# A whole recommender forward pass in raw Bass: index clamping and gathers, bottom MLP, feature projection, pairwise dots, and top MLP, synchronised by hand over five engines

A Trainium2 kernel in raw Bass, reviewed for correctness before it was run.

## The reference

~~~python
import numpy as np
import jax
import jax.numpy as jnp
def _softmax(x, axis=-1):
    return jax.nn.softmax(x, axis=axis)
def _gelu(x):
    return jax.nn.gelu(x, approximate=True)
def _silu(x):
    return jax.nn.silu(x)
def _sigmoid(x):
    return jax.nn.sigmoid(x)
def _layernorm(x, axis=-1, eps=1e-05):
    m = jnp.mean(x, axis=axis, keepdims=True)
    v = jnp.var(x, axis=axis, keepdims=True)
    return (x - m) / jnp.sqrt(v + eps)
def _scatter_add(tgt, idx, src, axis=0):
    return tgt.at[idx].add(src)
def _segment_sum(src, seg, n):
    return jax.ops.segment_sum(src, seg, n)
kernel_name = 'mk_rec_standalone_d1_rec_r8_c0e6f3'
def setup_inputs(seed: int=0):
    np.random.seed(seed)
    _w = jnp.asarray
    def _rec_inputs():
        import jax
        import jax.numpy as jnp
        _rk = jax.random.key(seed)
        r_num = -0.000520686 + 1.00062 * jax.random.normal(jax.random.fold_in(_rk, 1), (512, 256), jnp.float32)
        r_cat = jnp.stack([jax.random.randint(jax.random.fold_in(jax.random.fold_in(_rk, 2), 0), (512,), 19, 199963, jnp.int32), jax.random.randint(jax.random.fold_in(jax.random.fold_in(_rk, 2), 1), (512,), 7, 199982, jnp.int32), jax.random.randint(jax.random.fold_in(jax.random.fold_in(_rk, 2), 2), (512,), 0, 199989, jnp.int32), jax.random.randint(jax.random.fold_in(jax.random.fold_in(_rk, 2), 3), (512,), 43, 199994, jnp.int32), jax.random.randint(jax.random.fold_in(jax.random.fold_in(_rk, 2), 4), (512,), 20, 24999, jnp.int32), jax.random.randint(jax.random.fold_in(jax.random.fold_in(_rk, 2), 5), (512,), 12, 199986, jnp.int32), jax.random.randint(jax.random.fold_in(jax.random.fold_in(_rk, 2), 6), (512,), 2, 199999, jnp.int32), jax.random.randint(jax.random.fold_in(jax.random.fold_in(_rk, 2), 7), (512,), 35, 199995, jnp.int32), jax.random.randint(jax.random.fold_in(jax.random.fold_in(_rk, 2), 8), (512,), 4, 199954, jnp.int32), jax.random.randint(jax.random.fold_in(jax.random.fold_in(_rk, 2), 9), (512,), 3, 199986, jnp.int32), jax.random.randint(jax.random.fold_in(jax.random.fold_in(_rk, 2), 10), (512,), 15, 24997, jnp.int32), jax.random.randint(jax.random.fold_in(jax.random.fold_in(_rk, 2), 11), (512,), 15, 199973, jnp.int32), jax.random.randint(jax.random.fold_in(jax.random.fold_in(_rk, 2), 12), (512,), 12, 199989, jnp.int32), jax.random.randint(jax.random.fold_in(jax.random.fold_in(_rk, 2), 13), (512,), 59, 199989, jnp.int32), jax.random.randint(jax.random.fold_in(jax.random.fold_in(_rk, 2), 14), (512,), 2, 199959, jnp.int32), jax.random.randint(jax.random.fold_in(jax.random.fold_in(_rk, 2), 15), (512,), 23, 199981, jnp.int32), jax.random.randint(jax.random.fold_in(jax.random.fold_in(_rk, 2), 16), (512,), 0, 199998, jnp.int32), jax.random.randint(jax.random.fold_in(jax.random.fold_in(_rk, 2), 17), (512,), 13, 199983, jnp.int32), jax.random.randint(jax.random.fold_in(jax.random.fold_in(_rk, 2), 18), (512,), 48, 199980, jnp.int32), jax.random.randint(jax.random.fold_in(jax.random.fold_in(_rk, 2), 19), (512,), 18, 199993, jnp.int32), jax.random.randint(jax.random.fold_in(jax.random.fold_in(_rk, 2), 20), (512,), 0, 199995, jnp.int32), jax.random.randint(jax.random.fold_in(jax.random.fold_in(_rk, 2), 21), (512,), 1, 199990, jnp.int32), jax.random.randint(jax.random.fold_in(jax.random.fold_in(_rk, 2), 22), (512,), 25, 24998, jnp.int32), jax.random.randint(jax.random.fold_in(jax.random.fold_in(_rk, 2), 23), (512,), 4, 199965, jnp.int32), jax.random.randint(jax.random.fold_in(jax.random.fold_in(_rk, 2), 24), (512,), 6, 199998, jnp.int32), jax.random.randint(jax.random.fold_in(jax.random.fold_in(_rk, 2), 25), (512,), 2, 199972, jnp.int32)], axis=1)
        return (r_num, r_cat)
    r_num, r_cat = _rec_inputs()
    def _L0_rec_setup():
        import jax, jax.numpy as jnp
        import numpy as np
        B = 1024
        NUM = 256
        F = 26
        V = 25000
        E = 64
        P = 128
        BOT = [NUM, 512, 256, 128]
        N = F + 1
        _TRIU = np.triu_indices(N, k=1)
        INTER = len(_TRIU[0])
        TOP = [NUM + INTER, 512, 256, 1]
        def _leaky(x):
            return jnp.where(x > 0, x, 0.01 * x)
        def _mlp_params(key, dims, scale=0.02):
            out = []
            for i, (a, b) in enumerate(zip(dims[:-1], dims[1:])):
                k = jax.random.fold_in(key, i)
                out.append((jax.random.normal(k, (a, b), dtype=jnp.float32) * scale, jnp.zeros((b,), dtype=jnp.float32)))
            return out
        def _forward(num, cat, tables, proj_w, proj_b, bot, top):
            x = num
            for w, b in bot:
                x = _leaky(x @ w + b)
            emb = jax.vmap(lambda t, i: t[i], in_axes=(0, 1))(tables, cat)
            sp = jnp.einsum('fbe,fep->fbp', emb, proj_w) + proj_b[:, None, :]
            feats = jnp.concatenate([x[None], sp], axis=0).transpose(1, 0, 2)
            dots = jnp.einsum('bne,bme->bnm', feats, feats)
            inter = dots[:, _TRIU[0], _TRIU[1]]
            out = jnp.concatenate([inter, num], axis=1)
            for w, b in top[:-1]:
                out = _leaky(out @ w + b)
            w, b = top[-1]
            out = jax.nn.sigmoid(out @ w + b)
            return out.squeeze(1)
        key = jax.random.key(seed)
        k = jax.random.split(key, 6)
        num = jax.random.normal(k[0], (B, NUM), dtype=jnp.float32)
        cat = jax.random.randint(k[1], (B, F), 0, V)
        tables = jax.random.normal(k[2], (F, V, E), dtype=jnp.float32) * 0.02
        proj_w = jax.random.normal(k[3], (F, E, P), dtype=jnp.float32) * 0.02
        proj_b = jnp.zeros((F, P), dtype=jnp.float32)
        bot = _mlp_params(k[4], BOT)
        top = _mlp_params(k[5], TOP)
        d = dict(num=num, cat=cat, tables=tables, proj_w=proj_w, proj_b=proj_b)
        for i, (w, b) in enumerate(bot):
            d[f'bot_w{i}'] = w
            d[f'bot_b{i}'] = b
        for i, (w, b) in enumerate(top):
            d[f'top_w{i}'] = w
            d[f'top_b{i}'] = b
        return d
    _L0_rec_all = _L0_rec_setup()
    _L0_rec_in = {k: v for k, v in _L0_rec_all.items() if k in ('tables', 'proj_w', 'proj_b', 'bot_w0', 'bot_b0', 'bot_w1', 'bot_b1', 'bot_w2', 'bot_b2', 'top_w0', 'top_b0', 'top_w1', 'top_b1', 'top_w2', 'top_b2')}
    del _L0_rec_all
    return {'r_num': r_num, 'r_cat': r_cat, 'L0_rec_tables': _L0_rec_in['tables'], 'L0_rec_proj_w': _L0_rec_in['proj_w'], 'L0_rec_proj_b': _L0_rec_in['proj_b'], 'L0_rec_bot_w0': _L0_rec_in['bot_w0'], 'L0_rec_bot_b0': _L0_rec_in['bot_b0'], 'L0_rec_bot_w1': _L0_rec_in['bot_w1'], 'L0_rec_bot_b1': _L0_rec_in['bot_b1'], 'L0_rec_bot_w2': _L0_rec_in['bot_w2'], 'L0_rec_bot_b2': _L0_rec_in['bot_b2'], 'L0_rec_top_w0': _L0_rec_in['top_w0'], 'L0_rec_top_b0': _L0_rec_in['top_b0'], 'L0_rec_top_w1': _L0_rec_in['top_w1'], 'L0_rec_top_b1': _L0_rec_in['top_b1'], 'L0_rec_top_w2': _L0_rec_in['top_w2'], 'L0_rec_top_b2': _L0_rec_in['top_b2']}
def reference(r_num, r_cat, L0_rec_tables, L0_rec_proj_w, L0_rec_proj_b, L0_rec_bot_w0, L0_rec_bot_b0, L0_rec_bot_w1, L0_rec_bot_b1, L0_rec_bot_w2, L0_rec_bot_b2, L0_rec_top_w0, L0_rec_top_b0, L0_rec_top_w1, L0_rec_top_b1, L0_rec_top_w2, L0_rec_top_b2):
    import jax
    import jax.numpy as jnp
    def _L0_rec_ref(num, cat, tables, proj_w, proj_b, bot_w0, bot_b0, bot_w1, bot_b1, bot_w2, bot_b2, top_w0, top_b0, top_w1, top_b1, top_w2, top_b2):
        import jax, jax.numpy as jnp
        import numpy as np
        B = 1024
        NUM = 256
        F = 26
        V = 25000
        E = 64
        P = 128
        BOT = [NUM, 512, 256, 128]
        N = F + 1
        _TRIU = np.triu_indices(N, k=1)
        INTER = len(_TRIU[0])
        TOP = [NUM + INTER, 512, 256, 1]
        def _leaky(x):
            return jnp.where(x > 0, x, 0.01 * x)
        def _mlp_params(key, dims, scale=0.02):
            out = []
            for i, (a, b) in enumerate(zip(dims[:-1], dims[1:])):
                k = jax.random.fold_in(key, i)
                out.append((jax.random.normal(k, (a, b), dtype=jnp.float32) * scale, jnp.zeros((b,), dtype=jnp.float32)))
            return out
        def _forward(num, cat, tables, proj_w, proj_b, bot, top):
            x = num
            for w, b in bot:
                x = _leaky(x @ w + b)
            emb = jax.vmap(lambda t, i: t[i], in_axes=(0, 1))(tables, cat)
            sp = jnp.einsum('fbe,fep->fbp', emb, proj_w) + proj_b[:, None, :]
            feats = jnp.concatenate([x[None], sp], axis=0).transpose(1, 0, 2)
            dots = jnp.einsum('bne,bme->bnm', feats, feats)
            inter = dots[:, _TRIU[0], _TRIU[1]]
            out = jnp.concatenate([inter, num], axis=1)
            for w, b in top[:-1]:
                out = _leaky(out @ w + b)
            w, b = top[-1]
            out = jax.nn.sigmoid(out @ w + b)
            return out.squeeze(1)
        bot = [(bot_w0, bot_b0), (bot_w1, bot_b1), (bot_w2, bot_b2)]
        top = [(top_w0, top_b0), (top_w1, top_b1), (top_w2, top_b2)]
        return _forward(num, cat, tables, proj_w, proj_b, bot, top)
    y = _L0_rec_ref(r_num, r_cat, L0_rec_tables, L0_rec_proj_w, L0_rec_proj_b, L0_rec_bot_w0, L0_rec_bot_b0, L0_rec_bot_w1, L0_rec_bot_b1, L0_rec_bot_w2, L0_rec_bot_b2, L0_rec_top_w0, L0_rec_top_b0, L0_rec_top_w1, L0_rec_top_b1, L0_rec_top_w2, L0_rec_top_b2)
    return y
_drawn_inputs = setup_inputs
def setup_inputs(seed=0):
    import zlib
    import numpy as np
    out = dict(_drawn_inputs(seed))
    spreads = {'L0_rec_proj_b': (0.0, 0.8),
     'L0_rec_bot_b0': (0.0, 0.8),
     'L0_rec_bot_b1': (0.0, 0.8),
     'L0_rec_bot_b2': (0.0, 0.8),
     'L0_rec_top_b0': (0.0, 2.0),
     'L0_rec_top_b1': (0.0, 2.0)}
    factors = {'r_num': 6.123,
     'L0_rec_tables': 8.0,
     'L0_rec_proj_w': 8.0,
     'L0_rec_bot_w0': 8.0,
     'L0_rec_bot_w1': 8.0,
     'L0_rec_bot_w2': 8.0,
     'L0_rec_top_w0': 5.958,
     'L0_rec_top_w1': 5.481,
     'L0_rec_top_w2': 3.76}
    for name, (base, spread) in spreads.items():
        noise = np.random.default_rng([zlib.crc32(name.encode()), seed]).standard_normal(out[name].shape)
        drawn = base * np.exp(spread * noise) if base else spread * noise
        out[name] = jnp.asarray(drawn.astype(out[name].dtype))
    for name, factor in factors.items():
        out[name] = (out[name] * factor).astype(out[name].dtype)
    return out
~~~

## The kernel

A first version; none has passed the check yet.

The kernel computes the full model for 512 samples in four tiles of 128. Embedding rows are gathered by GpSimd, transposed and projected in pairs against zero-padded weights, and packed into 32-slot feature buffers, so that one matmul yields the pairwise dots of four samples. The diagonal blocks are copied out by VectorE and ScalarE and moved by DMA into a partition-major layout for the top MLP. The next tile's gathers, transposes and projections are interleaved with the dots and top MLP of the previous tile, with every hand-over carried by a counted semaphore.

~~~python
import concourse.bass as bass
from concourse import mybir
from contextlib import ExitStack
def recommender_kernel(
    nc: bass.Bass,
    r_num: bass.AP,
    r_cat: bass.AP,
    tables: bass.AP,
    proj_w: bass.AP,
    proj_b: bass.AP,
    bot_w0: bass.AP,
    bot_b0: bass.AP,
    bot_w1: bass.AP,
    bot_b1: bass.AP,
    bot_w2: bass.AP,
    bot_b2: bass.AP,
    top_w0: bass.AP,
    top_b0: bass.AP,
    top_w1: bass.AP,
    top_b1: bass.AP,
    top_w2: bass.AP,
    top_b2: bass.AP,
    out: bass.AP,
):
    fp32 = mybir.dt.float32
    i32 = mybir.dt.int32
    u32 = mybir.dt.uint32
    ALU = mybir.AluOpType
    ACT = mybir.ActivationFunctionType
    P = 128
    BATCH, NUM = r_num.shape
    NF, VOCAB, EMB = tables.shape
    TILES = BATCH // P
    PAIRS = NF // 2
    FEATS = NF + 1
    SLOTS = 32
    QUAD = P // SLOTS
    QUADS = P // QUAD
    GROUP = 8
    GROUPS = QUADS // GROUP
    PER_BANK = 4
    COLS = FEATS - 1
    INTER = FEATS * (FEATS - 1) // 2
    CH = [(lo, min(P, INTER - lo)) for lo in range(0, INTER, P)]
    NUMC = NUM // P
    H0, H1, H2 = bot_w0.shape[1], bot_w1.shape[1], bot_w2.shape[1]
    G0, G1 = top_w0.shape[1], top_w1.shape[1]
    LEAK = 0.01
    def row(n):
        return n * (FEATS - 1) - n * (n - 1) // 2
    MOVES = []
    for n in range(FEATS - 1):
        lo, hi = row(n), row(n + 1)
        while lo < hi:
            end = min(hi, (lo // P + 1) * P)
            MOVES.append((n, lo, end))
            lo = end
    table_rows = tables.rearrange("f v e -> (f v) e")
    with ExitStack() as ctx:
        def sb(name, shape, dt=fp32):
            return ctx.enter_context(nc.sbuf_tensor(name, shape, dt))
        def pb(name, shape):
            return ctx.enter_context(nc.psum_tensor(name, shape, fp32))
        def sem(name):
            return ctx.enter_context(nc.semaphore(name))
        cat = sb("cat", [P, TILES, NF], i32)
        first_row = sb("first_row", [P, NF], i32)
        wrap = sb("wrap", [P, TILES, NF])
        wrapped = sb("wrapped", [P, TILES, NF])
        clamped = sb("clamped", [P, TILES, NF])
        index = sb("index", [P, TILES, NF], i32)
        ident = sb("ident", [P, P])
        num = sb("num", [P, TILES, NUM])
        numT = sb("numT", [P, NUMC, BATCH])
        wp = sb("wp", [P, NF, P])
        pbias = sb("pbias", [P, NF])
        wb0 = sb("wb0", [P, NUMC, H0])
        wb1 = sb("wb1", [P, H0 // P, H1])
        wb2 = sb("wb2", [P, H1 // P, H2])
        bb0 = sb("bb0", [P, H0 // P])
        bb1 = sb("bb1", [P, H1 // P])
        bb2 = sb("bb2", [P, H2 // P])
        wt0 = sb("wt0", [P, len(CH), G0])
        wt0n = sb("wt0n", [P, NUMC, G0])
        wt1 = sb("wt1", [P, G0 // P, G1])
        wt2 = sb("wt2", [P, G1 // P])
        bt0 = sb("bt0", [P, G0 // P])
        bt1 = sb("bt1", [P, G1 // P])
        bt2 = sb("bt2", [1, 1])
        hb0 = sb("hb0", [P, H0 // P, BATCH])
        hb1 = sb("hb1", [P, H1 // P, BATCH])
        xbot = sb("xbot", [P, BATCH])
        emb = sb("emb", [P, NF, EMB])
        embT = sb("embT", [P, 2, P])
        feats = [sb(f"feats{i}", [P, P, SLOTS]) for i in range(2)]
        dots = sb("dots", [SLOTS, COLS, P])
        inter = sb("inter", [P, len(CH), P])
        ht0 = sb("ht0", [P, G0 // P, P])
        ht1 = sb("ht1", [P, G1 // P, P])
        bot_pre = sb("bot_pre", [P, 2, BATCH])
        top0_pre = sb("top0_pre", [P, G0 // P, P])
        top1_pre = sb("top1_pre", [P, G1 // P, P])
        score = sb("score", [1, BATCH])
        ps_t = pb("ps_t", [P, 4, P])[:, 0, :]
        ps_p = pb("ps_p", [P, 4, P])[:, 0:2, :]
        ps_g = [pb(f"ps_g{i}", [P, GROUP, P]) for i in range(2)]
        ps_h = [pb(f"ps_h{i}", [P, 512]) for i in range(2)]
        cat_loaded = sem("cat_loaded")
        first_ready = sem("first_ready")
        index_step = sem("index_step")
        index_ready = sem("index_ready")
        num_loaded = sem("num_loaded")
        bot0_loaded = sem("bot0_loaded")
        bot1_loaded = sem("bot1_loaded")
        bot2_loaded = sem("bot2_loaded")
        proj_loaded = sem("proj_loaded")
        top0_loaded = sem("top0_loaded")
        top1_loaded = sem("top1_loaded")
        ident_zeroed = sem("ident_zeroed")
        ident_ready = sem("ident_ready")
        padded = sem("padded")
        gathered = [sem(f"gathered{j}") for j in range(PAIRS)]
        num_transposed = sem("num_transposed")
        num_placed = sem("num_placed")
        hidden_done = sem("hidden_done")
        hidden_read = sem("hidden_read")
        bot_placed = sem("bot_placed")
        emb_transposed = sem("emb_transposed")
        emb_placed = sem("emb_placed")
        projected = sem("projected")
        feats_placed = sem("feats_placed")
        x_placed = sem("x_placed")
        dots_done = sem("dots_done")
        dots_by_dve = sem("dots_by_dve")
        dots_by_act = sem("dots_by_act")
        relaid = sem("relaid")
        top0_placed = sem("top0_placed")
        top1_placed = sem("top1_placed")
        stored = sem("stored")
        BOT = (H0 + H1 + H2) // P
        TOP0, TOP1 = G0 // P, G1 // P
        TOP = TOP0 + TOP1 + 1
        def top_block(t, i):
            return BOT + TOP * t + i
        block = ctx.enter_context(nc.Block())
        def by_sample(t):
            return feats[t % 2][:].rearrange("p (q g) n -> p g q n", g=QUAD)
        def dots_block(t, group, g):
            src = ps_g[group % 2][SLOTS * g:SLOTS * g + SLOTS, :, COLS * g:COLS * g + COLS]
            q0 = QUADS * g + GROUP * group
            return dots[:, :, q0:q0 + GROUP], src.rearrange("n q m -> n m q")
        @block.sync
        def _(sp):
            sp.dma_start(cat[:], r_cat.rearrange("(t p) f -> p t f", p=P)).then_inc(cat_loaded, 16)
            sp.dma_start(num[:], r_num.rearrange("(t p) c -> p t c", p=P)).then_inc(num_loaded, 16)
            sp.dma_start(bb0[:], bot_b0.rearrange("(c p) -> p c", p=P),
                         allow_slow_non_contiguous=True).then_inc(bot0_loaded, 16)
            even_odd = proj_w.rearrange("(j two) e p -> two e j p", two=2)
            wp_pairs = wp[:].rearrange("q (j two) p -> q j two p", two=2)
            for half in range(2):
                sp.dma_start(wp_pairs[EMB * half:EMB * half + EMB, :, half, :],
                             even_odd[half]).then_inc(proj_loaded, 16)
            sp.dma_start(pbias[:], proj_b.rearrange("f p -> p f"),
                         allow_slow_non_contiguous=True).then_inc(proj_loaded, 16)
            sp.dma_start(wb2[:], bot_w2.rearrange("(c p) h -> p c h", p=P)).then_inc(bot2_loaded, 16)
            sp.dma_start(bb2[:], bot_b2.rearrange("(c p) -> p c", p=P),
                         allow_slow_non_contiguous=True).then_inc(bot2_loaded, 16)
            for c, (lo, rows) in enumerate(CH):
                sp.dma_start(wt0[0:rows, c, :], top_w0[lo:lo + rows, :]).then_inc(top0_loaded, 16)
            sp.dma_start(wt0n[:], top_w0[INTER:INTER + NUM, :].rearrange("(c p) h -> p c h", p=P)
                         ).then_inc(top0_loaded, 16)
            sp.dma_start(bt0[:], top_b0.rearrange("(c p) -> p c", p=P),
                         allow_slow_non_contiguous=True).then_inc(top0_loaded, 16)
            sp.dma_start(wt1[:], top_w1.rearrange("(c p) h -> p c h", p=P)).then_inc(top1_loaded, 16)
            sp.dma_start(bt1[:], top_b1.rearrange("(c p) -> p c", p=P),
                         allow_slow_non_contiguous=True).then_inc(top1_loaded, 16)
            sp.dma_start(wt2[:], top_w2.rearrange("(c p) h -> p (c h)", p=P),
                         allow_slow_non_contiguous=True).then_inc(top1_loaded, 16)
            sp.dma_start(bt2[:], top_b2.rearrange("(p c) -> p c", p=1)).then_inc(top1_loaded, 16)
            for t in range(TILES):
                sp.wait_ge(dots_by_dve, 2 * GROUPS * (t + 1))
                sp.wait_ge(dots_by_act, 2 * GROUPS * (t + 1))
                if t > 0:
                    sp.wait_ge(hidden_done, top_block(t - 1, TOP0))
                for n, lo, hi in MOVES:
                    m = n + 1 + lo - row(n)
                    sp.dma_start(inter[lo % P:lo % P + hi - lo, lo // P, :],
                                 dots[n:n + 1, m - 1:m - 1 + hi - lo, :]).then_inc(relaid, 16)
            sp.wait_ge(hidden_read, top_block(TILES, 0))
            sp.dma_start(out.rearrange("(o b) -> o b", o=1), score[:]).then_inc(stored, 16)
            sp.wait_ge(stored, 16)
        @block.gpsimd
        def _(pool):
            nc.gpsimd.iota(first_row[:], [[VOCAB, NF]], base=0, channel_multiplier=0).then_inc(first_ready, 1)
            nc.gpsimd.memset(ident[:], 0.0).then_inc(ident_zeroed, 1)
            pool.wait_ge(ident_zeroed, 1)
            nc.gpsimd.affine_select(out=ident[:], in_=ident[:], compare_op=ALU.not_equal, fill=1.0, base=0,
                                    pattern=[[-1, P]], channel_multiplier=1).then_inc(ident_ready, 1)
            pool.wait_ge(index_ready, 1)
            for t in range(TILES):
                for f in range(NF):
                    if t > 0 and f % 2 == 0:
                        pool.wait_ge(emb_transposed, PAIRS * (t - 1) + f // 2 + 1)
                    nc.gpsimd.indirect_dma_start(
                        emb[:, f, :], None, table_rows,
                        bass.IndirectOffsetOnAxis(ap=index[:, t, f:f + 1].bitcast(u32), axis=0),
                    ).then_inc(gathered[f // 2], 16)
        @block.scalar
        def _(act):
            act.dma_start(wb0[:], bot_w0.rearrange("(c p) h -> p c h", p=P)).then_inc(bot0_loaded, 16)
            act.dma_start(wb1[:], bot_w1.rearrange("(c p) h -> p c h", p=P)).then_inc(bot1_loaded, 16)
            act.dma_start(bb1[:], bot_b1.rearrange("(c p) -> p c", p=P),
                          allow_slow_non_contiguous=True).then_inc(bot1_loaded, 16)
            def add_bias(dst, src, bias):
                return nc.scalar.activation(dst, src, ACT.Identity, bias=bias)
            def bottom(i, bias):
                act.wait_ge(hidden_done, i + 1)
                if i >= 2:
                    act.wait_ge(bot_placed, i - 1)
                add_bias(bot_pre[:, i % 2, :], ps_h[i % 2][:], bias).then_inc(hidden_read, 1)
            def place_x(t):
                if t >= 2:
                    act.wait_ge(dots_done, GROUPS * (t - 1))
                nc.scalar.copy(by_sample(t)[:, :, :, 0],
                               xbot[:, P * t:P * t + P].rearrange("p (g q) -> p g q", g=QUAD)).then_inc(x_placed, 1)
            def place_emb(k):
                act.wait_ge(emb_transposed, k + 1)
                if k >= 2:
                    act.wait_ge(projected, k - 1)
                nc.scalar.copy(embT[:, k % 2, :], ps_t).then_inc(emb_placed, 1)
            def place_dots(t, group):
                act.wait_ge(dots_done, GROUPS * t + group + 1)
                if group == 0 and t > 0:
                    act.wait_ge(relaid, 16 * len(MOVES) * t)
                for g in (2, 3):
                    dst, src = dots_block(t, group, g)
                    nc.scalar.copy(dst, src).then_inc(dots_by_act, 1)
            def top0(t):
                if t > 0:
                    act.wait_ge(top0_placed, TOP0 * t)
                for h in range(TOP0):
                    i = top_block(t, h)
                    act.wait_ge(hidden_done, i + 1)
                    add_bias(top0_pre[:, h, :], ps_h[i % 2][:, 0:P], bt0[:, h:h + 1]).then_inc(hidden_read, 1)
            def top1(t):
                if t > 0:
                    act.wait_ge(top1_placed, TOP1 * t)
                for h in range(TOP1):
                    i = top_block(t, TOP0 + h)
                    act.wait_ge(hidden_done, i + 1)
                    add_bias(top1_pre[:, h, :], ps_h[i % 2][:, 0:P], bt1[:, h:h + 1]).then_inc(hidden_read, 1)
            def top2(t):
                i = top_block(t, TOP0 + TOP1)
                act.wait_ge(hidden_done, i + 1)
                nc.scalar.activation(score[0:1, P * t:P * t + P], ps_h[i % 2][0:1, 0:P], ACT.Sigmoid,
                                     bias=bt2[:]).then_inc(hidden_read, 1)
            act.wait_ge(bot0_loaded, 32)
            for h in range(H0 // P):
                bottom(h, bb0[:, h:h + 1])
            for t in range(TILES):
                if t > 0:
                    place_x(t)
                for j in range(PAIRS):
                    place_emb(PAIRS * t + j)
                    if t == 0:
                        if j == 1:
                            act.wait_ge(bot1_loaded, 32)
                        if j in (2, 4):
                            h = j // 2 - 1
                            bottom(H0 // P + h, bb1[:, h:h + 1])
                        if j == 5:
                            act.wait_ge(bot2_loaded, 32)
                            bottom(H0 // P + H1 // P, bb2[:])
                            act.wait_ge(bot_placed, H0 // P + H1 // P + 1)
                            place_x(0)
                            act.wait_ge(top0_loaded, 16 * (len(CH) + 2))
                            act.wait_ge(top1_loaded, 64)
                    else:
                        if j < 2 * GROUPS and j % 2 == 1:
                            place_dots(t - 1, j // 2)
                        if j == 11:
                            top0(t - 1)
                        if j == 12:
                            top1(t - 1)
                            top2(t - 1)
            for group in range(GROUPS):
                place_dots(TILES - 1, group)
            top0(TILES - 1)
            top1(TILES - 1)
            top2(TILES - 1)
        @block.vector
        def _(dve):
            dve.wait_ge(cat_loaded, 16)
            nc.vector.tensor_scalar(wrap[:], cat[:], 0.0, float(VOCAB), ALU.is_lt, ALU.mult).then_inc(index_step, 1)
            dve.wait_ge(index_step, 1)
            nc.vector.tensor_tensor(wrapped[:], wrap[:], cat[:], ALU.add).then_inc(index_step, 1)
            dve.wait_ge(index_step, 2)
            nc.vector.tensor_scalar(clamped[:], wrapped[:], float(VOCAB - 1), 0.0, ALU.min, ALU.max
                                    ).then_inc(index_step, 1)
            dve.wait_ge(index_step, 3)
            dve.wait_ge(first_ready, 1)
            nc.vector.tensor_tensor(index[:], clamped[:], first_row[:].unsqueeze(1).broadcast_to([P, TILES, NF]),
                                    ALU.add).then_inc(index_ready, 1)
            wp_pairs = wp[:].rearrange("q (j two) p -> q j two p", two=2)
            nc.vector.memset(wp_pairs[EMB:P, :, 0, :], 0.0)
            nc.vector.memset(wp_pairs[0:EMB, :, 1, :], 0.0)
            for buf in feats:
                last = nc.vector.memset(buf[:, :, FEATS:SLOTS], 0.0)
            last.then_inc(padded, 1)
            for c in range(NUMC):
                dve.wait_ge(num_transposed, c + 1)
                nc.vector.tensor_copy(numT[:, c, :], ps_g[0][:].rearrange("p q b -> p (q b)")[
                    :, BATCH * c:BATCH * c + BATCH]).then_inc(num_placed, 1)
            def place_feats(k):
                t, j = k // PAIRS, k % PAIRS
                dve.wait_ge(projected, k + 1)
                if t >= 2 and j == 0:
                    dve.wait_ge(dots_done, GROUPS * (t - 1))
                nc.vector.tensor_tensor(
                    by_sample(t)[:, :, :, 2 * j + 1:2 * j + 3],
                    ps_p.rearrange("p f (g q) -> p g q f", g=QUAD),
                    pbias[:, 2 * j:2 * j + 2].unsqueeze(1).unsqueeze(1).broadcast_to([P, QUAD, QUADS, 2]),
                    ALU.add).then_inc(feats_placed, 1)
            def place_dots(t, group):
                dve.wait_ge(dots_done, GROUPS * t + group + 1)
                if group == 0 and t > 0:
                    dve.wait_ge(relaid, 16 * len(MOVES) * t)
                for g in (0, 1):
                    dst, src = dots_block(t, group, g)
                    nc.vector.tensor_copy(dst, src).then_inc(dots_by_dve, 1)
            def leaky(dst, pre):
                return nc.vector.scalar_tensor_tensor(out=dst, in0=pre, scalar=LEAK, in1=pre,
                                                      op0=ALU.mult, op1=ALU.max)
            def bottom(i, dst):
                dve.wait_ge(hidden_read, i + 1)
                leaky(dst, bot_pre[:, i % 2, :]).then_inc(bot_placed, 1)
            def top0(t):
                if t > 0:
                    dve.wait_ge(hidden_done, top_block(t - 1, TOP0 + TOP1))
                for h in range(TOP0):
                    dve.wait_ge(hidden_read, top_block(t, h) + 1)
                    leaky(ht0[:, h, :], top0_pre[:, h, :]).then_inc(top0_placed, 1)
            def top1(t):
                if t > 0:
                    dve.wait_ge(hidden_done, top_block(t, 0))
                for h in range(TOP1):
                    dve.wait_ge(hidden_read, top_block(t, TOP0 + h) + 1)
                    leaky(ht1[:, h, :], top1_pre[:, h, :]).then_inc(top1_placed, 1)
            for h in range(H0 // P):
                bottom(h, hb0[:, h, :])
            dve.wait_ge(proj_loaded, 48)
            for t in range(TILES):
                for j in range(PAIRS):
                    k = PAIRS * t + j
                    if k > 0:
                        place_feats(k - 1)
                    if t == 0:
                        if j in (2, 4):
                            h = j // 2 - 1
                            bottom(H0 // P + h, hb1[:, h, :])
                        if j == 5:
                            bottom(H0 // P + H1 // P, xbot[:])
                    else:
                        if j < 2 * GROUPS and j % 2 == 1:
                            place_dots(t - 1, j // 2)
                        if j == 11:
                            top0(t - 1)
                        if j == 12:
                            top1(t - 1)
            place_feats(PAIRS * TILES - 1)
            for group in range(GROUPS):
                place_dots(TILES - 1, group)
            top0(TILES - 1)
            top1(TILES - 1)
        @block.tensor
        def _(pe):
            def transpose_pair(k):
                t, j = k // PAIRS, k % PAIRS
                pe.wait_ge(gathered[j], 32 * (t + 1))
                if k > 0:
                    pe.wait_ge(emb_placed, k)
                nc.tensor.transpose(ps_t, emb[:, 2 * j:2 * j + 2, :].rearrange("p f e -> p (f e)"),
                                    ident[:]).then_inc(emb_transposed, 1)
            def project_pair(k):
                j = k % PAIRS
                pe.wait_ge(emb_placed, k + 1)
                if k > 0:
                    pe.wait_ge(feats_placed, k)
                for f in range(2):
                    last = nc.tensor.matmul(ps_p[:, f, :], wp[:, 2 * j + f, :], embT[:, k % 2, :],
                                            start=True, stop=True)
                last.then_inc(projected, 1)
            def free_bank(i):
                if i >= 2:
                    pe.wait_ge(hidden_read, i - 1)
            def bottom(i, w, h, x, start, stop):
                chunks = w.shape[1]
                for c in range(start, stop):
                    last = nc.tensor.matmul(ps_h[i % 2][:], w[:, c, P * h:P * h + P], x[:, c, :],
                                            start=(c == 0), stop=(c == chunks - 1))
                if stop == chunks:
                    last.then_inc(hidden_done, 1)
            def dot_quads(t, lo, hi):
                buf = feats[t % 2]
                if lo == 0:
                    pe.wait_ge(feats_placed, PAIRS * (t + 1))
                    pe.wait_ge(x_placed, t + 1)
                for q in range(lo, hi):
                    group = q // GROUP
                    if q % GROUP == 0 and GROUPS * t + group >= 2:
                        pe.wait_ge(dots_by_dve, 2 * (GROUPS * t + group - 1))
                        pe.wait_ge(dots_by_act, 2 * (GROUPS * t + group - 1))
                    four = buf[:, QUAD * q:QUAD * q + QUAD, :]
                    last = nc.tensor.matmul(ps_g[group % 2][:, q % GROUP, 0:QUAD * COLS],
                                            four.rearrange("p g n -> p (g n)"), four[:, :, 1:FEATS],
                                            start=True, stop=True)
                    if q % GROUP == GROUP - 1:
                        last.then_inc(dots_done, 1)
            def top0(t):
                for h in range(TOP0):
                    i = top_block(t, h)
                    cols = slice(P * h, P * h + P)
                    free_bank(i)
                    for c in range(NUMC):
                        nc.tensor.matmul(ps_h[i % 2][:, 0:P], wt0n[:, c, cols], numT[:, c, P * t:P * t + P],
                                         start=(c == 0), stop=False)
                    if h == 0:
                        pe.wait_ge(relaid, 16 * len(MOVES) * (t + 1))
                    for c, (lo, rows) in enumerate(CH):
                        last = nc.tensor.matmul(ps_h[i % 2][:, 0:P], wt0[0:rows, c, cols], inter[0:rows, c, :],
                                                start=False, stop=(c == len(CH) - 1))
                    last.then_inc(hidden_done, 1)
            def top1(t):
                for h in range(TOP1):
                    i = top_block(t, TOP0 + h)
                    cols = slice(P * h, P * h + P)
                    free_bank(i)
                    for c in range(TOP0):
                        if h == 0:
                            pe.wait_ge(top0_placed, TOP0 * t + c + 1)
                        last = nc.tensor.matmul(ps_h[i % 2][:, 0:P], wt1[:, c, cols], ht0[:, c, :],
                                                start=(c == 0), stop=(c == TOP0 - 1))
                    last.then_inc(hidden_done, 1)
            def top2(t):
                i = top_block(t, TOP0 + TOP1)
                free_bank(i)
                for c in range(TOP1):
                    pe.wait_ge(top1_placed, TOP1 * t + c + 1)
                    last = nc.tensor.matmul(ps_h[i % 2][0:1, 0:P], wt2[:, c:c + 1], ht1[:, c, :],
                                            start=(c == 0), stop=(c == TOP1 - 1))
                last.then_inc(hidden_done, 1)
            pe.wait_ge(ident_ready, 1)
            pe.wait_ge(num_loaded, 16)
            flat_g = ps_g[0][:].rearrange("p q b -> p (q b)")
            for c in range(NUMC):
                for t in range(TILES):
                    col = BATCH * c + P * t
                    last = nc.tensor.transpose(flat_g[:, col:col + P], num[:, t, P * c:P * c + P], ident[:])
                last.then_inc(num_transposed, 1)
            pe.wait_ge(num_placed, NUMC)
            pe.wait_ge(bot0_loaded, 32)
            for h in range(H0 // P):
                free_bank(h)
                bottom(h, wb0, h, numT, 0, NUMC)
            for t in range(TILES):
                for j in range(PAIRS):
                    k = PAIRS * t + j
                    transpose_pair(k)
                    if k == 1:
                        pe.wait_ge(proj_loaded, 48)
                        pe.wait_ge(padded, 1)
                    if k > 0:
                        project_pair(k - 1)
                    if t == 0:
                        if j == 1:
                            pe.wait_ge(bot1_loaded, 32)
                            pe.wait_ge(bot_placed, H0 // P)
                        if 1 <= j <= 4:
                            h, half = (j - 1) // 2, (j - 1) % 2
                            if half == 0:
                                free_bank(H0 // P + h)
                            bottom(H0 // P + h, wb1, h, hb0, 2 * half, 2 * half + 2)
                        if j == 5:
                            pe.wait_ge(bot2_loaded, 32)
                            pe.wait_ge(bot_placed, H0 // P + H1 // P)
                            free_bank(H0 // P + H1 // P)
                            bottom(H0 // P + H1 // P, wb2, 0, hb1, 0, H1 // P)
                            pe.wait_ge(top0_loaded, 16 * (len(CH) + 2))
                            pe.wait_ge(top1_loaded, 64)
                    else:
                        if j < 2 * GROUPS:
                            dot_quads(t - 1, 4 * j, 4 * j + 4)
                        if j == 11:
                            top0(t - 1)
                        if j == 12:
                            top1(t - 1)
                            top2(t - 1)
            project_pair(PAIRS * TILES - 1)
            dot_quads(TILES - 1, 0, QUADS)
            top0(TILES - 1)
            top1(TILES - 1)
            top2(TILES - 1)
_INS = ["r_num", "r_cat", "L0_rec_tables", "L0_rec_proj_w", "L0_rec_proj_b",
        "L0_rec_bot_w0", "L0_rec_bot_b0", "L0_rec_bot_w1", "L0_rec_bot_b1", "L0_rec_bot_w2", "L0_rec_bot_b2",
        "L0_rec_top_w0", "L0_rec_top_b0", "L0_rec_top_w1", "L0_rec_top_b1", "L0_rec_top_w2", "L0_rec_top_b2"]
def kernel(**inputs):
    import numpy as _np
    import concourse.bacc as _bacc
    from concourse import mybir as _mybir
    from concourse.bass_utils import run_bass_kernel_spmd as _run
    nc = _bacc.Bacc("TRN2", target_bir_lowering=False, num_devices=1)
    arrays, args = {}, []
    for name in _INS:
        a = _np.ascontiguousarray(inputs[name])
        arrays[f"in_{name}_dram"] = a
        args.append(nc.dram_tensor(f"in_{name}_dram", a.shape, _mybir.dt.from_np(a.dtype), kind="ExternalInput").ap())
    batch = arrays["in_r_num_dram"].shape[0]
    args.append(nc.dram_tensor("out_0_dram", (batch,), _mybir.dt.float32, kind="ExternalOutput").ap())
    recommender_kernel(nc, *args)
    r = _run(nc, [arrays], core_ids=[0])
    return r.results[0]["out_0_dram"]
~~~

## The check

The check is the build for the chip, then a run in the instruction-level simulator with its race detector on. The run must end, and the outputs must be finite and agree with the reference within bounds. The ways it can end:

A. it passes
B. a data race: two accesses to the same memory (SBUF, PSUM or DRAM) that nothing orders, a PSUM bank conflict among them
C. a semaphore race: a wait that different increments can meet, or an increment or clear that is not ordered with a wait and can change what the wait sees
D. deadlock or hang: instructions wait on each other for ever, whether the build finds the cycle, the simulator stops, or the run times out
E. NaN or inf turns up in an output or on the way
F. wrong values: finite, but they differ from the reference by more than the check allows
G. a read of memory that was never written or still holds another tile's data, or an access out of bounds
H. the build refuses the kernel: no space, an operand or instruction that the hardware rules do not allow, or a check of the builder such as low-precision accumulation
I. the chip stops the program with an error

## The review, before the run

Sizes: TILES=4, PAIRS=13, GROUPS=4, INTER=351, BOT=7, TOP=7. `MOVES` has 28 entries: 26 rows plus splits at 128 (row 5 spans 120–141) and 256 (row 12 spans 246–260). SBUF use is roughly 130 KiB per partition. PSUM is exactly eight banks: `ps_t` 1, `ps_p` 1, `ps_g` 2×2, `ps_h` 2.

**Dots and relayout, the riskiest logic.**
- Quad q holds samples 32g+q, in `place_x` and `place_feats` alike. `dots_block` writes to `QUADS * g + GROUP * group`, so sample order is restored.
- `row(n)` matches the triu offsets, and `m - 1` matches rhs columns `1:FEATS`.
- Pad slots 27–31 are zeroed in both buffers before `padded`, so all 128 output rows are defined.
- `ps_g` reuse: group G waits for `2 * (G - 1)` on both copy counters, which is every copy through group G-2. DVE reads quadrants 0 and 1 and ACT reads 2 and 3. They share a bank but not a quadrant, which the Trainium skill's PSUM page says is safe.
- `dots` reuse waits `relaid` at 448·t. `inter` reuse waits `hidden_done` at `top_block(t - 1, TOP0)`. PE reaches that only after waiting for all of the previous tile's moves, so increments of two tiles cannot mix.

**Feature buffers.** Tile t≥2 waits `dots_done` ≥ 4(t-1) in both `place_x` and `place_feats`, so tile t-2 has been read. ACT and DVE write disjoint columns.

**Gather.** `gathered[j]` is waited at 32(t+1). The next pair of gathers is issued only after `emb_transposed` for the same slot, so partial counts cannot satisfy the wait. Indices stay below 650000, exact in fp32, and are clamped to 24999 before the table offset is added.

**Single-slot PSUM.** `ps_t` is guarded by `emb_placed` ≥ k and `ps_p` by `feats_placed` ≥ k. `embT[k % 2]` is guarded by `projected` ≥ k-1, and `ps_h[i % 2]` by `hidden_read` ≥ i-1. Numeric transposes use one bank per `c`, so DVE reads bank 0 while PE writes bank 1. PE waits `num_placed` before `ps_g[0]` returns.

**MLP buffers.**
- `bot_pre` is reused after `bot_placed` ≥ i-1.
- `top0_pre` and `top1_pre` wait for the previous tile's `top*_placed`.
- `ht0` waits for the previous `top1`, and `ht1` for the previous `top2`.
- `wt0` and `inter` use only 95 rows of the last chunk, so nothing unwritten is read.

**Load counts.** bot0, bot1 and bot2 are 32 each, proj 48, top0 80, top1 64. All are waited at their full totals.

**Deadlock.**
- At t=0, j=5, PE needs `bot_placed` 6, which DVE supplies at j=4. ACT needs 7, which DVE supplies after PE's block 6.
- At j=4 of later tiles, PE needs copies that ACT and DVE make at j=1; at j=6, those made at j=3.
- At j=11, `relaid` depends on the j=7 copies.
- The tail runs in the same order on every engine. The store waits for `hidden_read` = 35, which is 7+28.

**Same-engine hazards.** The index chain on DVE waits `index_step` between operations, and the identity waits `ident_zeroed`. No other engine reads its own recent output.

**Numerics.** All matmuls are fp32, max(0.01x, x) equals the leaky function, and the top weights are split at row 351 as in the concatenation. Accumulation groups each own their bank.

**Least trust: operand forms at build.**
- The relayout DMA pairs a `[len, 128]` destination with a `[1, len, 128]` source.
- The dots matmul pairs a `[128, 104]` output with a `[128, 4, 26]` moving operand.
- `top_w2.rearrange("(c p) h -> p (c h)", p=P)` merges a stride-128 dimension with one of size 1.

Element counts agree in all three, but a strict shape check would refuse the first two. `place_feats` uses three free dimensions, which the skill's scalar-operand page gives as the tensor-tensor layout. A race detector coarser than bytes or quadrants could also object to the interleaved writes in `feats`, `wp` and `dots`, or to the split `ps_g` reads.

Chances: A 0.70, B 0.08, C 0.02, D 0.03, E 0.01, F 0.04, G 0.02, H 0.09, I 0.01.

Forecast: A

## The result

The version passed the check.

## Why

The version passed, so the build accepted every operand form, the race detector reported nothing, the run ended, and the output was finite and within bounds. No earlier version and no run with a part left out is shown. Every slip named below is therefore reasoned from the code and was not run.

**`ps_g` between PE, VectorE and ScalarE.** Each group adds two to `dots_by_dve` and two to `dots_by_act`. Before reusing a buffer, PE waits on both counters for `2 * (GROUPS * t + group - 1)`. For tile 0, group 2 that is 2, exactly group 0's copies on each engine. In the closing `dot_quads(TILES - 1, 0, QUADS)`, waiting one group less, or on one counter only, would let PE write over products still being copied. The first use as dots storage is covered by `pe.wait_ge(num_placed, NUMC)`, since the numeric transposes used `ps_g[0]` before.

The two copying engines take `for g in (0, 1)` and `for g in (2, 3)`, so they read different 32-partition quadrants. Dividing each 26-column block between the two engines instead would have put both in the same bank and quadrant with nothing ordering them.

**`dots` and `inter`, one buffer each.** There are 28 moves per tile, so `16 * len(MOVES) * t` is 448·t. Both copying engines wait for it before group 0 of a later tile. The sync engine starts the next tile's moves only after those copies, so increments of two tiles cannot mix. `inter` is overwritten only after `sp.wait_ge(hidden_done, top_block(t - 1, TOP0))`, which counts all four first-layer blocks that read it. The `relaid` wait on the copying engines repeats an order that PE already gives: `top0(t - 1)` waits for the same total before PE computes tile t's dots, so the copies' `dots_done` wait implies it.

**`emb`, one buffer for four tiles.** From tile 1 on, the gathers for pair j wait for `PAIRS * (t - 1) + f // 2 + 1` on `emb_transposed`. PE transposes that pair only at `32 * (t + 1)`, the full total of both gathers. A wait at `32 * t + 16` could be met by parts of two gathers.

**Indices.** Most columns of `r_cat` are drawn up to almost 200000, while each table has 25000 rows. The line with `ALU.min, ALU.max` limits the row before `first_row` is added. Agreement with the reference, within the check's bounds, indicates that its lookup limits such indices in the same way. Without the limit, many gathers would land in another feature's table, and the last features' could pass row 649999.

**Projection weights.** The DMAs fill partitions 0–63 of even features and 64–127 of odd ones. The two `memset` calls on `wp_pairs` fill the opposite halves, so the writes need no mutual order. PE waits for `proj_loaded` at 48 and for `padded`. Swapping the halves in both the DMAs and the `memset` calls would multiply each embedding by its partner's weights.

**Accumulation.** In `ps_p` and `ps_g` several matmuls share a bank, but each has `start=True, stop=True`, so none depends on a neighbour's written-bits. Multi-step sums run only in `ps_h`, one open group per bank. The half-finished `wb1` sums at t=0 are interleaved only with writes to `ps_t` and `ps_p`.

The pass does not settle how close the output came to its bound, nor which waits are needed rather than merely sufficient. The `ALU.is_lt` branch for negative indices is not exercised, because every drawn range starts at 0 or above.

## On a chip

The Trainium skill's "ScalarE: Activation LUTs" page gives `Sigmoid` a generation budget of 40 ULP and says results are not fp32-exact. Nothing shown is a run on a chip, so the concurrent ScalarE and VectorE reads of one `ps_g` bank remain unobserved there.

## The review in hindsight

The forecast was right. The deciding step was counting `ps_g` reuse, "every copy through group G-2", and pairing it with the quadrant split between the two copying engines. The 448·t total for `relaid` closed the second large risk. The three operand forms named as least trusted were all accepted by the build.

Three steps were looser than the conclusion needed.

- "Accumulation groups each own their bank" is too broad. Four dots outputs share each `ps_g` bank and two projections share `ps_p`. They are safe because each is a single matmul with `start=True, stop=True`; the statement does hold for the multi-step sums in `ps_h`.
- The index check said rows are clamped to 24999 but did not compare that with the reference. The `randint` limits near 200000 make the out-of-range rule decide most gathers, so it deserved a line of its own.
- The zero halves of `wp` were mentioned only as something a coarse detector might dislike. The review did not trace which partitions the DMAs and the `memset` calls write, nor match them to the pair layout after the transpose.

None of these changed the outcome.

## What to carry to other kernels

When two engines drain one PSUM buffer, check that the writer waits on both engines' counters, and that simultaneous readers stay in different banks or different 32-partition quadrants. When several DMAs share a semaphore, wait for the full total of the batch, and check that the next batch cannot start before that total has been reached. Where several matmul outputs share a bank, ask whether any of them accumulates over more than one instruction. Compare the range of drawn indices with the table size, and the kernel's out-of-range rule with the reference's.
